# A change to a kernel

A Trainium2 kernel in raw Bass. Each change is traced through the code before it is run; then its result is given, and at the end why.

## The kernel

This version passes the check below. Parts that the changes do not touch are left out, as marked.

~~~python
import math
from contextlib import ExitStack
import concourse.bass as bass
from concourse import mybir
P = 128
F32 = mybir.dt.float32
BF16 = mybir.dt.bfloat16
F16 = mybir.dt.float16
F32R = mybir.dt.float32r
I32 = mybir.dt.int32
ALU = mybir.AluOpType
ACT = mybir.ActivationFunctionType
AX_X = mybir.AxisListType.X
RMAX = bass.bass_isa.ReduceOp.max
SILU_2MOM = 1.679177
# ... lines 16 to 19 left out
        self.turn, self.used, self.at = 0, [0] * banks, {}
# ... lines 21 to 31 left out
def graph_block_kernel(nc, A, out):
    N, D = A["x"].shape
    E = A["src"].shape[0]
    NT = -(-N // P)
    NP = NT * P
    C = D // P
    MUL = A["L0_gnn_W_up0"].shape[0]
    HID = A["L0_gnn_W_mlp2"].shape[0]
    R = A["edge_attr_8"].shape[1]
    Y = A["edge_attr_4"].shape[1]
    J = 4
# ... lines 43 to 54 stand in the diff
    HALVES = 4
    EU = HALVES * 2 * P
    EDGE_UNITS = -(-(E + GRAIN) // EU)
    assert (E // GRAIN + 1) * GRAIN + EU <= EPAD
# ... lines 59 to 62 left out
    QUANTITIES = 10
# ... lines 64 to 68 left out
    with ctx:
        def sb(name, shape, dt=F32):
            return ctx.enter_context(nc.sbuf_tensor(name, shape, dt))
        def sem(name):
            return ctx.enter_context(nc.semaphore(name))
# ... lines 74 to 76 left out
        edge_in = dram("edge_in", (EPAD, R))
# ... lines 78 to 80 left out
        ident = sb("ident", [P, P])
# ... lines 82 to 104 left out
        big_a = sb("big_a", [P, NT * NP])
        with ExitStack() as overlay:
            shid_lo = overlay.enter_context(nc.sbuf_tensor("shid_lo", [P, 2, SC, TG], F32R))
        H1 = A["L1_gnn_b1"].shape[0]
        HC = H1 // P
        GW2_FIRST = 5
# ... lines 111 to 116 stand in the diff
        k_rows = big_b[:, 0:NT * D].rearrange("p (t d) -> p t d", d=D)
        v_rows = big_b[:, NT * D:2 * NT * D].rearrange("p (t d) -> p t d", d=D)
        msg_rows = big_b[:, 0:NT * QUANTITIES * MUL].rearrange("p (t d) -> p t d", d=QUANTITIES * MUL)
# ... lines 120 to 130 stand in the diff
            w2_lo = sb_r("w2_lo", [P, 2, D])
        with ExitStack() as overlay:
            overlay.enter_context(nc.sbuf_tensor("ahead_of_z", [P, NT * D], F32R))
            z_hi = overlay.enter_context(nc.sbuf_tensor("z_hi", [P, NT, D], F32R))
        with ExitStack() as overlay:
            z2_rest = overlay.enter_context(nc.sbuf_tensor("z2_rest", [P, HC, NP], F32R))
        wide = sb("wide", [P, 5 * C * D])
        def weight(region, i):
            return region[:, i * C * D:(i + 1) * C * D].rearrange("p (c d) -> p c d", d=D)
        spare_a, spare_b = big_a[:, 2 * NT * D:], big_b[:, 2 * NT * D:]
        w_rows = {"Wk": weight(wide, 0), "Wv": weight(wide, 1), "Wl": weight(wide, 2), "Wq": weight(big_a, 0)}
        w_T = {"Wk": weight(wide, 3), "Wv": weight(wide, 4), "Wl": weight(spare_a, 0)}
        m2, m3 = weight(wide, 0), weight(wide, 1)
        mix_bias = sb("mix_bias", [P, D])
        w_up = sb("w_up", [P, 2, MUL])
# ... lines 146 to 152 stand in the diff
        w_out = sb("w_out", [P, 2, 2, MUL])
        dst_int = sb("dst_int", [P, UNITS, J], I32)
        src_int = sb("src_int", [P, UNITS, J], I32)
        edge_y = spare_b[:, 0:UNITS * J * Y].rearrange("p (u k) -> p u k", u=UNITS)
        class Space:
            def __init__(self, region):
                self.region, self.used = region, 0
            def take(self, n):
                self.used += n
                assert self.used <= self.region.shape[-1]
                return self.region[:, self.used - n:self.used]
# ... lines 164 to 174 left out
        src_low = record_space.take(UNITS * J).bitcast(I32).rearrange("p (u j) -> p u j", j=J)
        src_f = record_space.take(UNITS * J).rearrange("p (u j) -> p u j", j=J)
        records = big_a[:, C * D:C * D + REC_UNITS * J * REC].rearrange("p (u j k) -> p u j k", j=J, k=REC)
        assert C * D + REC_UNITS * J * REC <= NT * D
        table_space = Space(table[:, NP // 2:])
        node_steps = table_space.take(NT * STEPS).rearrange("p (a n) -> p a n", a=NT)
# ... lines 181 to 190 stand in the diff
        record = [edge_space2.take(2 * REC).rearrange("p (j k) -> p j k", j=2) for q in range(HALVES)]
        hot = [edge_space2.take(2 * GRAIN).rearrange("p (j n) -> p j n", j=2) for q in range(HALVES)]
        hot_y = [edge_space2.take(2 * Y * GRAIN).rearrange("p (j y n) -> p j y n", j=2, y=Y) for q in range(HALVES)]
        hot_low = [edge_space2.take(P).bitcast(BF16).rearrange("p (j n) -> p j n", j=2) for q in range(HALVES)]
        hot_step = [edge_space2.take(NT * STEPS).bitcast(BF16).rearrange("p (j a n) -> p j a n", j=2, a=NT) for q in range(HALVES)]
        block_steps = [edge_space2.take(NT * STEPS).rearrange("p (a n) -> p a n", a=NT) for k in range(2)]
        msg_stage = [edge_space2.take(3 * MUL) for k in range(2)]
        adj_stage = [edge_space2.take(NT * STEPS).rearrange("p (a n) -> p a n", a=NT) for k in range(2)]
        edge_space2.take(max(0, mlp_space.used - edge_space2.used))
        first_record = [edge_space2.take(2 * REC).rearrange("p (j k) -> p j k", j=2) for q in range(2)]
        edge_space3 = Space(big_b)
        prod = [edge_space3.take(2 * 8 * MUL).rearrange("p (j c u) -> p j c u", j=2, c=8) for q in range(HALVES)]
# ... lines 203 to 208 stand in the diff
        ring = BankRing(8)
        ring.plan([("wT", w, c) for w in ("Wk", "Wv", "Wl") for c in range(C)])
# ... lines 211 to 235 left out
        loads = {}
# ... lines 237 to 244 left out
        padding_ready = sem("padding_ready")
# ... lines 246 to 250 left out
        sender_stored = sem("sender_stored")
# ... lines 252 to 263 stand in the diff
        w4_ready = sem("w4_ready")
        hi_ready = sem("hi_ready")
        record_loaded = [sem(f"record_loaded{q}") for q in range(HALVES)]
        records_ready = sem("records_ready")
        records_stored = sem("records_stored")
        gathered = [sem(f"gathered{q}") for q in range(HALVES)]
# ... lines 270 to 456 left out
        for g, turn in enumerate(TURN_TILES):
# ... lines 458 to 543 left out
        def _(sp):
            sp.wait_ge(padding_ready, 1)
# ... lines 546 to 558 left out
            sp.dma_start(edge_in[0:E, :].rearrange("(a b) r -> a (b r)", a=split),
                         A["edge_attr_8"].rearrange("(a b) r -> a (b r)", a=split)).then_inc(loads["edge_in"], 16)
            sp.wait_ge(padding_ready, 2)
            zero_row = zeros16[0:1, :].bitcast(F32)
            for e0 in range(E, EPAD, D // 2 // R):
                n = min(D // 2 // R, EPAD - e0)
# ... lines 565 to 573 stand in the diff
                sp.dma_start(w_mlp3[half, half], A["L0_gnn_W_mlp3"]).then_inc(loads["mlp"], 16)
                sp.dma_start(w_mlp4[half, :], A["L0_gnn_W_mlp4"]).then_inc(loads["mlp"], 16)
            for k in range(2):
                sp.dma_start(w_out[:, k, :, :], A[f"L0_gnn_W_out{k}"].rearrange("(c p) v -> p c v", p=P))\
                    .then_inc(loads["mlp"], 16)
# ... lines 579 to 590 left out
                             zeros16[:, :].bitcast(F32).unsqueeze(1).to_broadcast([P, TILES - sure, D // 2])).then_inc(tokens_zeroed, 16)
            sp.wait_ge(records_ready, 1)
# ... lines 593 to 598 stand in the diff
            sp.wait_ge(records_stored, 16)
            sp.wait_ge(products_done, 8)
            first = sp.value_load(span[0:1, 0, 0:1], min_val=0, max_val=XPAD - P)
# ... lines 602 to 617 stand in the diff
                sp.dma_start(h3_slot[q][:, :, :].bitcast(F32),
                             edge_hidden[:, q % 2, :, :, x].rearrange("h t c x -> (t c) h x"))\
                    .then_inc(half_loaded[q], 16)
            def record_load(q, s, x):
                sp.wait_ge(gathered[q], s * 32)
                sp.sem_inc(loop_entered, 1)
                sp.wait_ge(hot_y_ready, s * 4 + q + 1)
                sp.wait_ge(hot_low_ready, s * 4 + q + 1)
                sp.wait_ge(step_ready, s * 4 + q + 1)
# ... lines 627 to 634 stand in the diff
                first = sp.value_load(span[0:1, 0, bass.ds(b, 1)], min_val=0, max_val=XPAD - P)
                sp.reg_mov(at, first)
                with sp.Fori(0, block_units(sp, b)) as u:
                    s = next_step(sp, step)
                    for c in range(2):
                        x0 = sp.snap(at, min_val=0, max_val=XPAD - P)
                        for q in (2 * c, 2 * c + 1):
                            hidden_load(q, s, bass.ds(x0, P))
                            record_load(q, s, bass.ds(x0, P))
                        sp.reg_add(at, at, P)
            s = next_step(sp, step)
# ... lines 646 to 652 stand in the diff
                for k in range(2):
                    sp.wait_ge(msg_stored[k], 64 * (1 + (last_block + 2 - k) // 2))
# ... lines 655 to 658 left out
            def spread(dst, name, what):
                sp.dma_start(dst, A[name].rearrange("(a d) -> a d", a=1).to_broadcast([P, A[name].shape[0]]))\
# ... lines 661 to 667 stand in the diff
                .then_inc(loads["biases"], 16)
            sp.dma_start(bias_rows[HC + SC - 1:HC + SC, 0:hidden_rows(SC - 1)],
                         flat_b1[(SC - 1) * P:SE * SF].rearrange("(c f) -> c f", c=1)).then_inc(loads["biases"], 16)
            def expert_weights(a, e, part):
                if part in (1, "1 first", "1 last"):
                    src = A["L0_ffn_W1"][bass.ds(e, 1), :, :] if not isinstance(e, int) else A["L0_ffn_W1"][e:e + 1, :, :]
                    src = src.rearrange("e (c p) f -> p (e c) f", p=P)
                    if part != "1 last":
                        sp.dma_start(ew1[a][:, 0:C // 2, :], src[:, 0:C // 2, :]).then_inc(ew1_loaded[a], 16)
                    if part != "1 first":
                        sp.dma_start(ew1[a][:, C // 2:, :], src[:, C // 2:, :]).then_inc(ew1_loaded[a], 16)
                else:
                    src = A["L0_ffn_W2"][bass.ds(e, 1), :, :] if not isinstance(e, int) else A["L0_ffn_W2"][e:e + 1, :, :]
                    src = src.rearrange("e (c p) d -> p (e c) d", p=P)
                    if part != "hi":
                        sp.dma_start(ew2_lo[a], src[:, 0:HALF, :]).then_inc(ew2_loaded[a], 16)
                    if part != "lo":
                        sp.dma_start(ew2_hi[a], src[:, HALF:FC, :]).then_inc(ew2_loaded[a], 16)
# ... lines 686 to 712 left out
            sp.dma_start(grid(big_b, a0, GW2_FIRST, D), gw2_rows[:, 0:GW2_FIRST, :]).then_inc(loads["gw1"], 16)
# ... lines 714 to 720 left out
            sp.dma_start(grid(big_b, 0, HC - GW2_FIRST, D), gw2_rows[:, GW2_FIRST:, :]).then_inc(loads["gw2_last"], 16)
# ... lines 722 to 733 left out
            sp.dma_start(grid(big_b, SHID_END, SC - 1 - SW2_FIRST, D), full_chunks[:, SW2_FIRST:, :]).then_inc(loads["sw2"], 16)
# ... lines 735 to 741 left out
            sp.wait_ge(out_stored, 16 * NT)
        @block.gpsimd
# ... lines 744 to 750 stand in the diff
            nc.gpsimd.iota(iota_nodes[:, :], [[1, NP]], base=0, channel_multiplier=0,
                           allow_small_or_imprecise_dtypes=True)
# ... lines 753 to 772 left out
            for tab, a, w in ((dst_int[:, :, :], A["dst"], 1), (src_int[:, :, :], A["src"], 1),
# ... lines 774 to 776 left out
                if q:
                    pool.dma_start(tab[0:q, FULL, :], a[FULL * U * w:(FULL * U + q * J) * w]
                                   .rearrange("(p k) -> p k", k=J * w)).then_inc(loads["edge_tables"], 16)
# ... lines 780 to 786 left out
            if rest:
                pool.dma_start(dst_groups[E // per_row:E // per_row + 1, 0:rest], A["dst"][E - rest:E].rearrange("(p k) -> p k", p=1))\
# ... lines 789 to 792 left out
            nc.gpsimd.tensor_copy(ident16[:, :], ident[:, :]).then_inc(consts_ready, 1)
# ... lines 794 to 808 stand in the diff
            def gather(q, indices):
                for j in range(2):
                    nc.gpsimd.indirect_dma_start(
                        out=sent[q][:, j, :], out_offset=None, in_=sender_table,
                        in_offset=bass.IndirectOffsetOnAxis(ap=indices[j], axis=0),
# ... lines 814 to 819 left out
            pool.sem_inc(hot_y_ready, 8)
# ... lines 821 to 824 left out
            with pool.Fori(0, NB) as b:
                with pool.Fori(0, block_units(pool, b)) as u:
                    s = next_step(pool, step)
                    for q in range(HALVES):
# ... lines 829 to 831 left out
                        pool.sem_inc(loop_entered, 1)
# ... lines 833 to 835 left out
                        pool.wait_ge(record_loaded[ahead], s * 16 + (q + 2) // HALVES * 16)
                        pool.wait_ge(products_done, s * 4 + q + 3)
                        pool.sem_inc(loop_entered, 1)
                        gather(ahead, record_senders(ahead))
            nc.gpsimd.memset(bias_rows, 0.0).then_inc(padding_ready, 1)
# ... lines 841 to 870 left out
            def tiles(start, end):
                with pool.Fori(start, end) as t:
                    pool.wait_ge(tile_transposed, t + 2)
                    pool.sem_inc(loop_entered, 1)
                    pool.dma_start(tile_rows, tokens_sorted[bass.ds(t * P + 2 * P, P), :]).then_inc(tile_loaded, 16)
                    pool.wait_ge(tile_out_ready, t + 2)
                    pool.sem_inc(loop_entered, 1)
                    pool.dma_start(mixed_sorted[bass.ds(t * P, P), :], tile_out).then_inc(tile_stored, 16)
                    pool.wait_ge(tile_stored, t * 16 + 16)
                    pool.sem_inc(tile_out_free, 1)
# ... lines 881 to 892 left out
        def _(act):
            def deviations(n, dst=rstd):
                act.wait_ge(stats_ready, n + 1)
                nc.scalar.activation(dst[:, :], meanvar[:, :, 1], ACT.Sqrt).then_inc(std_ready, 1)
# ... lines 897 to 905 left out
            for t in range(NT):
                full, free = filled(act, ("sender", t))
                nc.scalar.activation(sender_rows[:, t, :], full, ACT.Copy, scale=MUL ** -0.5).then_inc(free, 1)
# ... lines 909 to 912 left out
            nc.scalar.activation(kv_T[HD:P, :, HD:P], full[HD:P, :, HD:P], ACT.Copy, scale=N ** -0.5).then_inc(free, 1)
# ... lines 914 to 927 left out
            def spread(dst, name, what):
                act.dma_start(dst, A[name].rearrange("(a d) -> a d", a=1).to_broadcast([P, A[name].shape[0]]))\
# ... lines 930 to 950 stand in the diff
            for k in range(2):
                act.sem_inc(msg_stored[k], 64)
# ... lines 953 to 958 left out
            def block_steps_of(b, k):
                act.wait_ge(block_steps_ready, b + 1)
                act.sem_inc(loop_entered, 1)
# ... lines 962 to 970 left out
            def block_flush(i, k, s):
                act.wait_ge(scatter_done, s * 4 + HALVES + 4)
# ... lines 973 to 977 left out
            def block_store(b, k):
                act.wait_ge(msg_flushed, b + 3)
                act.sem_inc(loop_entered, 1)
                at = 0
                for g, n in enumerate((3, 2, 2, 3)):
                    act.dma_start(msg_dram[bass.ds(b * BLOCK, BLOCK), at * MUL:(at + n) * MUL],
                                  msg_stage[k][g * GRAIN:g * GRAIN + BLOCK, 0:n * MUL]).then_inc(msg_stored[k], 16)
# ... lines 985 to 1008 left out
            act.sem_inc(loop_entered, 1)
# ... lines 1010 to 1015 left out
            def messages(t):
# ... lines 1017 to 1019 left out
                nc.scalar.activation(msg_T[:, t % 2, 0:D], full, ACT.Copy, scale=alpha).then_inc(free, 1)
# ... lines 1021 to 1054 left out
            def tile_T_half(n):
                act.wait_ge(tile_transposed, n)
                for c in range(C // 2, C):
                    last = nc.scalar.activation(tile_T[:, c, :], tile_psum(c), ACT.Identity,
                                                scale=ln_g[:, c, :], bias=ln_b[:, c, :])
                last.then_inc(tile_T_half_ready, 1)
            act.wait_ge(tiles_ready, 1)
            act.sem_inc(gelu_done, UP_BANKS)
# ... lines 1063 to 1083 left out
            for t in range(NT + 1):
                if t < NT:
                    root(t)
                if t:
                    act.wait_ge(ln_ready[3], t)
                    nc.scalar.activation(z_hi[:, t - 1, :], xn2_rows[:, t - 1, :], ACT.Copy, scale=dinv[:, t - 1:t]).then_inc(z_ready, 1)
# ... lines 1090 to 1094 left out
            def sums(t):
# ... lines 1096 to 1098 left out
                nc.scalar.activation(ah_rows[:, t % 2, :], full, ACT.Copy, scale=dinv[:, t:t + 1]).then_inc(free, 1)
# ... lines 1100 to 1112 left out
            for t in range(NT):
                full, _ = filled(act, ("y2", t))
                nc.scalar.activation(z2_hi[:, t, :], full, ACT.Copy, scale=dinv[:, t:t + 1]).then_inc(z_ready, 1)
# ... lines 1116 to 1136 left out
            for c in range(C):
                full, free = filled(act, ("m5", c))
                nc.scalar.activation(m5[:, c, :], full, ACT.Copy, scale=k_scale[:, c:c + 1]).then_inc(free, 1)
# ... lines 1140 to 1156 left out
            def sw2_leading(g, j):
# ... lines 1158 to 1164 left out
                nc.scalar.activation(w2_hi[0:r, j % 2, :], sw2[j][0:r, :], ACT.Copy, scale=hidden_w[0:r, j:j + 1]).then_inc(sw2_hi_ready, 1)
# ... lines 1166 to 1185 left out
        def _(dve):
            steps = [0]
            def settle(ins):
                steps[0] += 1
                ins.then_inc(dve_step, 1)
                dve.wait_ge(dve_step, steps[0])
            def layer_norm(src, dst, n):
# ... lines 1193 to 1205 left out
                for t in range(NT):
                    nc.vector.tensor_scalar(dst[:, t, :], src[:, t, :], meanvar[:, t, 0:1], rstd[:, t:t + 1],
                                            ALU.subtract, ALU.mult).then_inc(ln_ready[n], 1)
# ... lines 1209 to 1257 left out
            nc.vector.tensor_tensor(drawn[:, :, :, Y + 1], src_f, drawn[:, :, :, Y], ALU.subtract).then_inc(records_ready, 1)
            dve.wait_ge(loads["mix_b"], 64)
            for t in range(NT):
                for w, b, dst in (("Wk", "bk", k_rows), ("Wv", "bv", v_rows)):
                    full, free = filled(dve, (w, t))
                    nc.vector.tensor_tensor(dst[:, t, :], full, b_row[b][:, :], ALU.add).then_inc(free, 1)
            full, free = filled(dve, ("mix_bias",))
            nc.vector.tensor_tensor(mix_bias[:, :], full, b_row["bl"][:, :], ALU.add).then_inc(free, 1)
            drained(dve, ("mix_bias",))
            for t in range(NT):
# ... lines 1268 to 1303 stand in the diff
            dve.sem_inc(adj_turned, 2)
# ... lines 1305 to 1400 left out
            for t in range(NT + 1):
                if t >= 4:
                    add_router_bias(t - 4)
                if t < NT:
# ... lines 1405 to 1407 left out
                    nc.vector.tensor_tensor(v, full[:, MUL:].rearrange("p (m u) -> p m u", m=3), v, ALU.add).then_inc(free, 1)
                    drained(dve, ("conv", t))
                    numbers[t] = moments(x_rows[:, t, :], t, True)
                if t:
                    inverse_roots(t - 1, numbers[t - 1], 2)
                    nc.vector.tensor_scalar(hx_rows[:, t - 1, :], x_rows[:, t - 1, :], meanvar[:, t - 1, 0:1], ln_root[:, t - 1, 1:2],
                                            ALU.subtract, ALU.mult).then_inc(ln_ready[2], 1)
# ... lines 1415 to 1425 left out
            nc.vector.tensor_tensor(gap[:, :], top_val[:, :, 1], top_val[:, :, 0], ALU.subtract).then_inc(gap_ready, 1)
# ... lines 1427 to 1476 left out
            def hidden_rest(t, f):
                dve.wait_ge(gelu_done, t * FC + f + UP_BANKS + 1)
                nc.vector.tensor_tensor(hid_lo[:, f % HID_SLOTS, :], hid[:, f % HID_SLOTS, :], hid_hi[:, f % HID_SLOTS, :].bitcast(F32),
                                        ALU.subtract).then_inc(hid_split, 1)
            def w2_rest(t, a, f):
                w2 = w2_chunk(a, f)
                dve.wait_ge(w2_hi_ready, t * FC + f + 1)
                nc.vector.tensor_tensor(w2_lo[:, f % 2, :], w2, w2_hi[:, f % 2, :].bitcast(F32), ALU.subtract).then_inc(w2_split, 1)
# ... lines 1485 to 1492 left out
            def z_rest(t):
                dve.wait_ge(z_ready, t + 1)
                nc.vector.scalar_tensor_tensor(z_lo[:, t, :], xn2_rows[:, t, :], dinv[:, t:t + 1], z_hi[:, t, :].bitcast(F32),
                                               ALU.mult, ALU.subtract).then_inc(z_split, 1)
            dve.sem_inc(tile_out_ready, 1)
            tile_transposed_out(1)
            dve.sem_inc(tile_out_free, 1)
            with dve.Fori(0, EX // 2) as i:
                bounds = expert_bounds(dve, i)
                for a in range(2):
                    with dve.Fori(bounds[a], bounds[a + 1]) as t:
# ... lines 1504 to 1512 left out
                        nc.vector.tensor_copy(tile_out, psum[:, Y_BANK, :]).then_inc(tile_out_ready, 1)
            for t in range(NT + 1):
# ... lines 1515 to 1518 left out
                if t:
                    u = t - 1
                    inverse_roots(u, numbers[u])
                    nc.vector.tensor_scalar(xn2_rows[:, u, :], x_rows[:, u, :], meanvar[:, u, 0:1], ln_root[:, u, 0:1],
                                            ALU.subtract, ALU.mult).then_inc(ln_ready[3], 1)
# ... lines 1524 to 1526 left out
            for t in range(NT):
                full, free = filled(dve, ("y2", t))
                dve.wait_ge(z_ready, NT + t + 1)
                nc.vector.scalar_tensor_tensor(z2_lo(t), full.rearrange("p (c n) -> p c n", c=C), dinv[:, t:t + 1],
                                               z2_hi[:, t, :].bitcast(F32).rearrange("p (c n) -> p c n", c=C),
                                               ALU.mult, ALU.subtract).then_inc(free, 1)
# ... lines 1533 to 1548 left out
            def queries(t):
                full, free = filled(dve, ("q", t))
                settle(nc.vector.tensor_reduce(q_max[:, :], heads(full), AX_X, ALU.max))
                nc.vector.tensor_tensor(heads(q_rows[:, t, :]), heads(full), q_max[:, :].unsqueeze(2).to_broadcast([P, HEADS, HD]),
                                        ALU.subtract).then_inc(free, 1)
# ... lines 1554 to 1596 left out
            def routing():
                full, free = filled(dve, ("route",))
                settle(nc.vector.tensor_reduce(route_f[:, 0:1], full[0:1, 0:PARTS], AX_X, ALU.max))
                nc.vector.tensor_scalar(route[:, :], full[0:1, 0:PARTS], route_f[:, 0:1], None, ALU.subtract).then_inc(free, 1)
# ... lines 1601 to 1635 left out
            def sw2_rest(g, j):
                r = hidden_rows(j)
                dve.wait_ge(sw2_hi_ready, g * SC + j + 1)
                nc.vector.scalar_tensor_tensor(w2_lo[0:r, j % 2, :], sw2[j][0:r, :], hidden_w[0:r, j:j + 1],
                                               w2_hi[0:r, j % 2, :].bitcast(F32), ALU.mult, ALU.subtract).then_inc(sw2_split, 1)
            for key in ffn_order():
# ... lines 1642 to 1650 left out
                elif key[0] == "up":
# ... lines 1652 to 1654 left out
                    nc.vector.tensor_tensor(shid_lo[0:r, g % 2, j, 0:n], shid_full[0:r, j % SHID_SLOTS, 0:n],
                                            shid_hi[0:r, g % 2, j, 0:n].bitcast(F32), ALU.subtract).then_inc(shid_split, 1)
# ... lines 1657 to 1667 left out
        def _(pe):
# ... lines 1669 to 1704 left out
            for c in range(C):
                for t in range(NT):
                    r = slice(0, rows(t))
                    last = nc.tensor.matmul(out_b[:, c * P:c * P + P], v_rows[r, t, c * P:c * P + P],
# ... lines 1709 to 1716 stand in the diff
            for c in range(C):
                drained(pe, ("m2", c))
# ... lines 1719 to 1732 left out
            for t in range(NT):
                out_b, full = claim(pe, ("mix", t))
                for c in range(C):
                    last = nc.tensor.matmul(out_b, xn_T[:, c, tile_cols[t]], m3[:, c, :], start=(c == 0), stop=(c == C - 1))
# ... lines 1737 to 1765 stand in the diff
                    last = nc.tensor.matmul(tile_w[q % 2][:, j, :], h3_slot[q][:, j, :], w4_lo[:, :], start=False, stop=True)
                last.then_inc(weights_done, 1)
            pe.sem_inc(weights_done, 8)
            pe.sem_inc(scatter_done, 8)
            pe.wait_ge(padding_ready, 2)
# ... lines 1771 to 1777 left out
            def block_work(b, k):
# ... lines 1779 to 1783 left out
                with pe.Fori(0, units) as u:
                    s = next_step(pe, step)
                    for q in range(HALVES):
                        ahead = (q + 2) % HALVES
                        pe.wait_ge(products_done, s * 4 + q + 5)
                        pe.wait_ge(half_loaded[ahead], s * 16 + (q + 2) // HALVES * 16)
# ... lines 1790 to 1903 left out
            pe.sem_inc(chunk_used, HID_SLOTS)
            with pe.Fori(0, EX // 2) as i:
                bounds = expert_bounds(pe, i)
                for a in range(2):
                    lo, hi = bounds[a:a + 2]
                    pe.wait_ge(ew1_loaded[a], i * 32 + 32)
                    pe.sem_inc(loop_entered, 1)
# ... lines 1911 to 2115 left out
~~~

## The check

Each version is built for the chip and then run in the instruction-level simulator with its race detector on. The run must end, and the outputs must be finite and agree with the reference within bounds. A version can fail by a data race, a semaphore race, a deadlock, NaN or inf, wrong values, a read of memory that it has not written, or a refusal by the build. The simulator fills memory that was never written with NaN and refuses most reads of bytes that still belong to an earlier tile.

## Change 1, to the kernel above

~~~diff
--- before.py
+++ after.py
@@ -43,12 +43,13 @@
     U = J * P
     UNITS = -(-E // U)
     FULL = E // U
-    PAIRS = 3
-    TURNS = -(-UNITS // (2 * PAIRS))
-    EPAD = TURNS * 2 * PAIRS * U
+    RING = 3
+    TURN_UNITS = 4
+    TURNS = -(-UNITS // TURN_UNITS)
+    EPAD = TURNS * TURN_UNITS * U
     XPAD = EPAD // J
     REC = 8
-    REC_UNITS = TURNS * 2 * PAIRS
+    REC_UNITS = TURNS * TURN_UNITS
     GRAIN, BLOCK = 32, 28
     NB = -(-N // BLOCK)
     assert NB % 2 == 1 and (NB - 1) * BLOCK + GRAIN <= NP
@@ -111,6 +112,8 @@
         with ExitStack() as overlay:
             overlay.enter_context(nc.sbuf_tensor("ahead_of_z2", [P, (HC - GW2_FIRST) * D], F32R))
             z2_hi = overlay.enter_context(nc.sbuf_tensor("z2_hi", [P, NT, D], F32R))
+        with ExitStack() as overlay:
+            h3_parts = overlay.enter_context(nc.sbuf_tensor("h3_parts", [P, RING, 2, 2, TURN_UNITS * P], F32R))
         big_b = sb("big_b", [P, NT * NP])
         ln_rows = big_a[:, 0:NT * D].rearrange("p (t d) -> p t d", d=D)
         sender_rows = big_a[:, NT * D:2 * NT * D].rearrange("p (t d) -> p t d", d=D)
@@ -120,11 +123,12 @@
         with ExitStack() as overlay:
             def sb_r(name, shape):
                 return overlay.enter_context(nc.sbuf_tensor(name, shape, F32R))
-            h3_parts = [sb_r(f"h3_parts{a}", [P, 2, 2, 2 * P]) for a in range(PAIRS)]
+            H3_OUT = RING * 2 * TURN_UNITS * P
+            sb_r("ahead_of_slots", [P, H3_OUT])
             h3_slot = [sb_r(f"h3_slot{q}", [P, 2, P]) for q in range(HALVES)]
             w4_hi = sb_r("w4_hi", [P, 4 * MUL])
             w4_lo = sb_r("w4_lo", [P, 4 * MUL])
-            OVERLAY = 2 * PAIRS * 4 * P + HALVES * 2 * P + 2 * 4 * MUL
+            OVERLAY = H3_OUT + HALVES * 2 * P + 2 * 4 * MUL
             W2_HI = A["L0_ffn_W1"].shape[2] // P // 2 * D
             sb_r("ahead_of_w2", [P, 2 * W2_HI - OVERLAY])
             w2_hi = sb_r("w2_hi", [P, 2, D])
@@ -146,7 +150,6 @@
         bq_col = sb("bq_col", [P, C])
         b_row = {n: sb(f"{n}_row", [P, D]) for n in ("bk", "bv", "bl")}
         kv_T = sb("kv_T", [P, C, P])
-        w_mlp1 = sb("w_mlp1", [J * R, 2, 2 * HID])
         w_mlp2 = sb("w_mlp2", [P, P])
         w_mlp3 = sb("w_mlp3", [P, P])
         w_mlp4 = sb("w_mlp4", [P, 4 * MUL])
@@ -181,10 +184,12 @@
         block_base = table_space.take(NB)
         span = table_space.take(2 * NB)[0:1, :].bitcast(I32).rearrange("p (k b) -> p k b", k=2)
         mlp_space = Space(wide[:, OVERLAY:])
-        ea_slot = [mlp_space.take(2 * J * R).rearrange("p (h k) -> p h k", h=2) for a in range(PAIRS)]
-        ea_T = [mlp_space.take(2 * P)[0:J * R, :] for a in range(PAIRS)]
-        h_slot = [mlp_space.take(4 * P) for a in range(PAIRS)]
-        h3_out = [mlp_space.take(4 * P) for a in range(PAIRS)]
+        ea_slot = [mlp_space.take(TURN_UNITS * J * R).rearrange("p (u k) -> p u k", u=TURN_UNITS) for a in range(RING)]
+        ea_T = [mlp_space.take(P) for a in range(RING)]
+        w_mlp1 = mlp_space.take(2 * 2 * 2 * HID).rearrange("p (w q m) -> p w q m", w=2, q=2)
+        mlp_space2 = Space(big_b[:, RING * 4 * TURN_UNITS * P:(NT - 1) * QUANTITIES * MUL])
+        h_slot = [mlp_space2.take(2 * TURN_UNITS * P).rearrange("p (k x) -> p k x", k=2) for a in range(RING)]
+        h3_out = [wide[:, a * 2 * TURN_UNITS * P:(a + 1) * 2 * TURN_UNITS * P].rearrange("p (q x) -> p q x", q=2) for a in range(RING)]
         edge_space = Space(xn_T[:, :, :].rearrange("p c n -> p (c n)")[:, 2 * D:])
         sent = [edge_space.take(2 * D).rearrange("p (j d) -> p j d", j=2) for q in range(HALVES)]
         edge_space2 = Space(wide[:, OVERLAY:])
@@ -203,6 +208,11 @@
         msg_T = wide[:, 0:4 * D].rearrange("p (k n) -> p k n", k=2)
         assert edge_space.used <= C * NP - 2 * D and max(mlp_space.used, edge_space2.used) <= 5 * C * D - OVERLAY
         psum = ctx.enter_context(nc.psum_tensor("psum", [P, 8, 512], F32))
+        halves = [slice(0, HID), slice(HID, 2 * HID)]
+        def layer_banks(n):
+            return psum[:, n % RING * 2:n % RING * 2 + 2, :]
+        def ea_bank(n):
+            return psum[:, 6 + n % 2, 0:P]
         msg_psum = [psum[:, k, 0:3 * MUL] for k in range(2)]
         adj_psum = [psum[:, 2 + k, 0:NT * STEPS] for k in range(2)]
         tile_w = [psum[:, 4 + 2 * q:6 + 2 * q, :] for q in range(2)]
@@ -252,12 +262,12 @@
         reach_ready = sem("reach_ready")
         reach_max_ready = sem("reach_max_ready")
         span_ready = sem("span_ready")
-        ea_loaded = [sem(f"ea_loaded{a}") for a in range(PAIRS)]
-        ea_transposed = [sem(f"ea_transposed{a}") for a in range(PAIRS)]
+        ea_loaded = [sem(f"ea_loaded{a}") for a in range(RING)]
+        ea_transposed = sem("ea_transposed")
         ea_T_ready = sem("ea_T_ready")
-        layer_done = [sem(f"layer_done{a}") for a in range(PAIRS)]
-        silu_done = [sem(f"silu_done{a}") for a in range(PAIRS)]
-        h3_stored = [sem(f"h3_stored{a}") for a in range(PAIRS)]
+        layer_done = [sem(f"layer_done{k}") for k in range(3)]
+        silu_done = [sem(f"silu_done{k}") for k in range(3)]
+        h3_stored = [sem(f"h3_stored{a}") for a in range(RING)]
         first_records_loaded = sem("first_records_loaded")
         h3_split = sem("h3_split")
         half_loaded = [sem(f"half_loaded{q}") for q in range(HALVES)]
@@ -565,9 +575,6 @@
                 sp.dma_start(edge_in[e0:e0 + n, :].rearrange("(a b) r -> a (b r)", a=1), zero_row[:, 0:n * R])\
                     .then_inc(loads["edge_in"], 16)
             sp.wait_ge(padding_ready, 3)
-            for j in range(J):
-                sp.dma_start(w_mlp1[R * j:R * j + R, j // 2, HID * (j % 2):HID * (j % 2) + HID], A["L0_gnn_W_mlp1"])\
-                    .then_inc(loads["mlp"], 16)
             for j in range(2):
                 half = slice(HID * j, HID * j + HID)
                 sp.dma_start(w_mlp2[half, half], A["L0_gnn_W_mlp2"]).then_inc(loads["mlp"], 16)
@@ -593,6 +600,12 @@
             record_rows = edge_records.rearrange("(x j) k -> x (j k)", j=J)
             sp.dma_start(record_rows.rearrange("(u p) k -> p u k", p=P),
                          records.rearrange("p u j k -> p u (j k)")).then_inc(records_stored, 16)
+            sp.wait_ge(padding_ready, 4)
+            for u in range(TURN_UNITS):
+                for j in range(J):
+                    row = (u * J + j) * R
+                    sp.dma_start(w_mlp1[row:row + R, u % 2, j // 2, HID * (j % 2):HID * (j % 2) + HID], A["L0_gnn_W_mlp1"])\
+                        .then_inc(loads["mlp"], 16)
             def record_cols(q):
                 return slice(q % 2 * 2 * REC, (q % 2 + 1) * 2 * REC)
             sp.wait_ge(span_ready, 1)
@@ -602,16 +615,14 @@
             for q in range(2):
                 sp.dma_start(first_record[q].rearrange("p j k -> p (j k)"),
                              record_rows[bass.ds(first, P), record_cols(q)]).then_inc(first_records_loaded, 16)
-            for a in range(PAIRS):
-                sp.sem_inc(h3_stored[a], 32)
             hidden_cols = edge_hidden.rearrange("h q t c x -> h c (q t) x")
-            with sp.Fori(0, TURNS) as i:
-                for a in range(PAIRS):
-                    sp.wait_ge(h3_split, i * PAIRS + a + 4)
-                    for h in range(2):
-                        sp.dma_start(hidden_cols[h, :, :, bass.ds(i * (2 * PAIRS * P) + 2 * a * P, 2 * P)],
-                                     h3_parts[a][h * HID:(h + 1) * HID, :, :, :].rearrange("p q t x -> p (q t) x").bitcast(F32))\
-                            .then_inc(h3_stored[a], 16)
+            for n in range(TURNS):
+                a = n % RING
+                sp.wait_ge(h3_split, n + 1)
+                for h in range(2):
+                    sp.dma_start(hidden_cols[h, :, :, n * TURN_UNITS * P:(n + 1) * TURN_UNITS * P],
+                                 h3_parts[h * HID:(h + 1) * HID, a, :, :, :].rearrange("p q t x -> p (q t) x").bitcast(F32))\
+                        .then_inc(h3_stored[a], 16)
             def hidden_load(q, s, x):
                 sp.wait_ge(weights_done, s * 4 + q + 1)
                 sp.sem_inc(loop_entered, 1)
@@ -627,8 +638,8 @@
                 sp.sem_inc(loop_entered, 1)
                 sp.dma_start(record[q].rearrange("p j k -> p (j k)"),
                              record_rows[x, record_cols(q)]).then_inc(record_loaded[q], 16)
-            for a in range(PAIRS):
-                sp.wait_ge(h3_stored[a], 32 + TURNS * 32)
+            for a in range(RING):
+                sp.wait_ge(h3_stored[a], len(range(a, TURNS, RING)) * 32)
             step = step_counter(sp, "sp_step")
             at = sp.alloc_register("sp_at")
             with sp.Fori(0, NB) as b:
@@ -646,7 +657,7 @@
             for q in range(2):
                 hidden_load(q, s, slice(0, P))
                 record_load(q, s, slice(0, P))
-            sp.wait_ge(padding_ready, 4)
+            sp.wait_ge(padding_ready, 5)
             sp.wait_ge(msg_flushed, NB + 2)
             for t in range(NT):
                 last_block = min((t * P + P - 1) // BLOCK, NB - 1)
@@ -661,7 +672,7 @@
                     .then_inc(loads[what], 16)
             filled(sp, ("routersT",))
             sp.dma_start(expert_b2[:, :], A["L0_ffn_b2"]).then_inc(loads["expert_b2"], 16)
-            sp.wait_ge(padding_ready, 5)
+            sp.wait_ge(padding_ready, 6)
             sp.dma_start(bias_rows[0:HC, :], A["L1_gnn_b1"].rearrange("(c f) -> c f", f=P)).then_inc(loads["biases"], 16)
             flat_b1 = A["L1_ffn_b1"].rearrange("e f -> (e f)")
             sp.dma_start(bias_rows[HC:HC + SC - 1, :], flat_b1[0:(SC - 1) * P].rearrange("(c f) -> c f", f=P))\
@@ -744,7 +755,6 @@
         def _(pool):
             nc.gpsimd.memset(x_rows[:, NT - 1, :], 0.0).then_inc(padding_ready, 1)
             nc.gpsimd.memset(zeros16[:, :], 0.0).then_inc(padding_ready, 1)
-            nc.gpsimd.memset(w_mlp1[:, :, :], 0.0)
             nc.gpsimd.memset(w_mlp2[:, :], 0.0)
             nc.gpsimd.memset(w_mlp3[:, :], 0.0).then_inc(padding_ready, 1)
             nc.gpsimd.memset(ident[:, :], 0.0).then_inc(ident_zeroed, 1)
@@ -794,15 +804,16 @@
             pool.wait_ge(reach_ready, 1)
             nc.gpsimd.partition_all_reduce(reach_all, reach, P, RMAX).then_inc(reach_max_ready, 1)
             pool.wait_ge(loads["edge_in"], 16 * (1 + PAD_DMAS))
-            with pool.Fori(0, TURNS) as i:
-                for a in range(PAIRS):
-                    pool.wait_ge(ea_transposed[a], i + 1)
-                    pool.dma_start(ea_slot[a][:, :, :], edge_in.rearrange("(u p j) r -> u p (j r)", p=P, j=J)
-                                 [bass.ds(i * (2 * PAIRS) + 2 * a, 2), :, :].rearrange("u p k -> p u k"))\
-                        .then_inc(ea_loaded[a], 16)
+            pool.wait_ge(ea_transposed, RING)
+            nc.gpsimd.memset(w_mlp1, 0.0).then_inc(padding_ready, 1)
+            for n in range(TURNS):
+                pool.wait_ge(ea_transposed, max(RING, n + 1))
+                pool.dma_start(ea_slot[n % RING][:, :, :], edge_in.rearrange("(u p j) r -> u p (j r)", p=P, j=J)
+                               [n * TURN_UNITS:(n + 1) * TURN_UNITS, :, :].rearrange("u p k -> p u k"))\
+                    .then_inc(ea_loaded[n % RING], 16)
             pool.wait_ge(records_ready, 1)
             nc.gpsimd.memset(msg_rows[P - GRAIN:P, NT - 1, :], 0.0).then_inc(padding_ready, 1)
-            pool.wait_ge(padding_ready, 4)
+            pool.wait_ge(padding_ready, 5)
             pool.wait_ge(sender_stored, 16)
             pool.wait_ge(span_ready, 1)
             pool.wait_ge(products_done, 8)
@@ -930,21 +941,23 @@
                     .then_inc(loads[what], 16)
             spread(router_bias[:, :], "L0_ffn_b_r", "router_bias")
             spread(b_row["bl"][:, :], "L1_gnn_b2", "router_bias")
-            for a in range(PAIRS):
-                act.sem_inc(silu_done[a], 3)
-            with act.Fori(0, TURNS) as i:
-                for layer in range(3):
-                    for a in range(PAIRS):
-                        act.wait_ge(layer_done[a], i * 3 + layer + 4)
-                        dst = h_slot[a][:, :]
-                        src = psum[:, 2 * a + 1, :]
-                        if layer == 2:
-                            act.wait_ge(h3_split, i * PAIRS + a + 1)
-                            dst = h3_out[a]
-                        scale = R ** -0.5 if layer == 0 else SILU_2MOM * HID ** -0.5
-                        nc.scalar.activation(dst, src, ACT.Silu, scale=scale).then_inc(silu_done[a], 1)
+            def silu(layer, n):
+                if not 0 <= n < TURNS:
+                    return
+                act.wait_ge(layer_done[layer], n + 1)
+                dst = h_slot[n % RING]
+                if layer == 2:
+                    dst = h3_out[n % RING]
+                    if n >= RING:
+                        act.wait_ge(h3_split, n - RING + 1)
+                scale = R ** -0.5 if layer == 0 else SILU_2MOM * HID ** -0.5
+                nc.scalar.activation(dst, layer_banks(n), ACT.Silu, scale=scale).then_inc(silu_done[layer], 1)
+            for n in range(TURNS + 2):
+                silu(2, n - 2)
+                silu(1, n - 1)
+                silu(0, n)
             act.wait_ge(span_ready, 1)
-            act.wait_ge(h3_split, PAIRS * (1 + TURNS))
+            act.wait_ge(h3_split, TURNS)
             act.sem_inc(step_ready, 8)
             act.sem_inc(msg_flushed, 2)
             act.sem_inc(adj_flushed, 2)
@@ -1268,36 +1281,34 @@
                 settle(nc.vector.tensor_tensor(x_rows[:, t, :], x_rows[:, t, :], mix_bias[:, :], ALU.add))
                 full, free = filled(dve, ("mix", t))
                 nc.vector.tensor_tensor(x_rows[:, t, :], full, x_rows[:, t, :], ALU.add).then_inc(free, 1)
-            dve.wait_ge(loads["mlp"], 16 * (J + 8))
+            dve.wait_ge(loads["mlp"], 16 * (TURN_UNITS * J + 8))
             settle(nc.vector.tensor_copy(w4_hi[:, :], w_mlp4[:, :]))
             nc.vector.tensor_tensor(w4_lo[:, :], w_mlp4[:, :], w4_hi[:, :].bitcast(F32), ALU.subtract).then_inc(w4_ready, 1)
-            def edge_inputs(a, turn, layers):
-                dve.wait_ge(ea_transposed[a], turn + 2)
-                dve.wait_ge(layer_done[a], layers)
-                nc.vector.tensor_copy(ea_T[a][:, :], psum[0:J * R, 2 * a, 0:2 * P]).then_inc(ea_T_ready, 1)
-            def split_hidden(a, turn, layers):
-                dve.wait_ge(silu_done[a], layers)
-                dve.wait_ge(h3_stored[a], turn * 32 + 32)
-                out_pair = h3_out[a].rearrange("p (q x) -> p q x", q=2)
-                settle_turn(nc.vector.tensor_copy(h3_parts[a][:, :, 0, :], out_pair), a, turn)
-                nc.vector.tensor_tensor(h3_parts[a][:, :, 1, :], out_pair, h3_parts[a][:, :, 0, :].bitcast(F32), ALU.subtract)\
+            def edge_inputs(n):
+                dve.wait_ge(ea_transposed, RING + n + 1)
+                if n >= RING:
+                    dve.wait_ge(layer_done[0], n - RING + 1)
+                nc.vector.tensor_copy(ea_T[n % RING], ea_bank(n)).then_inc(ea_T_ready, 1)
+            def split_hidden(n):
+                a = n % RING
+                dve.wait_ge(silu_done[2], n + 1)
+                if n >= RING:
+                    dve.wait_ge(h3_stored[a], n // RING * 32)
+                nc.vector.tensor_copy(h3_parts[:, a, :, 0, :], h3_out[a]).then_inc(hi_ready, 1)
+                dve.wait_ge(hi_ready, n + 1)
+                nc.vector.tensor_tensor(h3_parts[:, a, :, 1, :], h3_out[a], h3_parts[:, a, :, 0, :].bitcast(F32), ALU.subtract)\
                     .then_inc(h3_split, 1)
-            def settle_turn(ins, a, turn):
-                ins.then_inc(hi_ready, 1)
-                dve.wait_ge(hi_ready, turn * PAIRS + a + 1)
             dve.sem_inc(hot_low_ready, 8)
             dve.sem_inc(products_done, 8)
-            for a in range(PAIRS):
-                dve.sem_inc(h3_split, 1)
-                edge_inputs(a, 0, 1)
-            with dve.Fori(0, TURNS - 1) as i:
-                for a in range(PAIRS):
-                    edge_inputs(a, i + 1, i * 3 + 4)
-                for a in range(PAIRS):
-                    split_hidden(a, i, i * 3 + 6)
-            for a in range(PAIRS):
-                split_hidden(a, TURNS - 1, (TURNS - 1) * 3 + 6)
-            dve.wait_ge(h3_split, PAIRS * (1 + TURNS))
+            edge_inputs(0)
+            for n in range(TURNS):
+                if n + 1 < TURNS:
+                    edge_inputs(n + 1)
+                if n >= 2:
+                    split_hidden(n - 2)
+            for n in range(TURNS - 2, TURNS):
+                split_hidden(n)
+            dve.wait_ge(h3_split, TURNS)
             dve.wait_ge(records_stored, 16)
             nc.vector.memset(adj_stage[1], 0.0)
             settle(nc.vector.memset(adj_T[:, :, N // BLOCK * BLOCK:], 0.0))
@@ -1709,8 +1720,7 @@
                                             k_rows[r, t, c * P:c * P + P], start=(t == 0), stop=(t == NT - 1))
             last.then_inc(full, 1)
             drained(pe, ("kvT",))
-            for a in range(PAIRS):
-                pe.sem_inc(ea_transposed[a], 1)
+            pe.sem_inc(ea_transposed, RING)
             for c in range(C):
                 out_b, full = claim(pe, ("m2", c))
                 nc.tensor.matmul(out_b, kv_T[:, c, :], w_T["Wl"][:, c, :], start=True, stop=True).then_inc(full, 1)
@@ -1737,29 +1747,56 @@
                 last.then_inc(full, 1)
             for b in range(8):
                 pe.wait_ge(bank_free[b], before_edges[b])
-            pe.wait_ge(loads["mlp"], 16 * (J + 8))
-            for a in range(PAIRS):
-                pe.sem_inc(layer_done[a], 3)
-            with pe.Fori(0, TURNS) as i:
-                for a in range(PAIRS):
-                    pe.wait_ge(ea_loaded[a], i * 16 + 16)
-                    pe.wait_ge(silu_done[a], i * 3 + 3)
-                    for h in range(2):
-                        last = nc.tensor.transpose(psum[0:J * R, 2 * a, h * P:h * P + P], ea_slot[a][:, h, :], ident[:, :])
-                    last.then_inc(ea_transposed[a], 1)
-                for a in range(PAIRS):
-                    pe.wait_ge(ea_T_ready, i * PAIRS + a + 1)
+            pe.wait_ge(loads["mlp"], 16 * (TURN_UNITS * J + 8))
+            def edge_inputs(n):
+                if n >= TURNS:
+                    return
+                pe.wait_ge(ea_loaded[n % RING], n // RING * 16 + 16)
+                if n >= 2:
+                    pe.wait_ge(ea_T_ready, n - 1)
+                for u in range(TURN_UNITS):
+                    last = nc.tensor.matmul(ea_bank(n)[u * J * R:(u + 1) * J * R, :], ea_slot[n % RING][:, u, :], ident[:, :],
+                                            start=True, stop=True)
+                last.then_inc(ea_transposed, 1)
+            def layer_1(n):
+                if not 0 <= n < TURNS:
+                    return
+                pe.wait_ge(ea_T_ready, n + 1)
+                if n >= RING:
+                    pe.wait_ge(silu_done[2], n - RING + 1)
+                for w in range(2):
                     for q in range(2):
-                        last = nc.tensor.matmul(psum[:, 2 * a + 1, q * 2 * P:(q + 1) * 2 * P], w_mlp1[:, q, :], ea_T[a][:, :],
-                                                start=True, stop=True)
-                    last.then_inc(layer_done[a], 1)
-                for layer, w in ((1, w_mlp2), (2, w_mlp3)):
-                    for a in range(PAIRS):
-                        pe.wait_ge(silu_done[a], i * 3 + 3 + layer)
-                        nc.tensor.matmul(psum[:, 2 * a + 1, :], w[:, :], h_slot[a][:, :], start=True, stop=True)\
-                            .then_inc(layer_done[a], 1)
-            for a in range(PAIRS):
-                pe.wait_ge(silu_done[a], 3 + 3 * TURNS)
+                        for k in range(2):
+                            part = slice(k * 2 * J * R, (k + 1) * 2 * J * R)
+                            last = nc.tensor.matmul(layer_banks(n)[:, k, (q * 2 + w) * P:(q * 2 + w + 1) * P], w_mlp1[part, w, q, :],
+                                                    ea_T[n % RING][part, :], start=True, stop=True)
+                last.then_inc(layer_done[0], 1)
+            def layer_2(n):
+                if not 0 <= n < TURNS:
+                    return
+                pe.wait_ge(silu_done[0], n + 1)
+                for q, h in ((0, 0), (1, 1), (1, 0), (0, 1)):
+                    rows_of, out_of = halves[h], halves[q]
+                    hidden = h_slot[n % RING].rearrange("p k (q x) -> p k q x", q=2)[rows_of, :, q, :]
+                    last = nc.tensor.matmul(layer_banks(n)[out_of, h, :].rearrange("p (k x) -> p k x", k=2),
+                                            w_mlp2[rows_of, rows_of], hidden, start=True, stop=True)
+                last.then_inc(layer_done[1], 1)
+            def layer_3(n):
+                if not 0 <= n < TURNS:
+                    return
+                pe.wait_ge(silu_done[1], n + 1)
+                for q, h in ((0, 0), (1, 1), (1, 0), (0, 1)):
+                    rows_of, out_of = halves[q], halves[h]
+                    last = nc.tensor.matmul(layer_banks(n)[out_of, q, :], w_mlp3[rows_of, rows_of], h_slot[n % RING][rows_of, h, :],
+                                            start=True, stop=True)
+                last.then_inc(layer_done[2], 1)
+            edge_inputs(0)
+            for n in range(TURNS + 2):
+                edge_inputs(n + 1)
+                layer_3(n - 2)
+                layer_2(n - 1)
+                layer_1(n)
+            pe.wait_ge(silu_done[2], TURNS)
             def tile_weights(q):
                 for j in range(2):
                     nc.tensor.matmul(tile_w[q % 2][:, j, :], h3_slot[q][:, j, :], w4_hi[:, :], start=True, stop=False)
~~~

### Trace

1. Hunks in order.
 - Constants: `PAIRS` becomes `RING = 3`, `TURN_UNITS = 4`; the formulas of `TURNS`, `EPAD` and `REC_UNITS` change.
 - `h3_parts` becomes one F32R tensor overlaid on the start of `big_b`; `ahead_of_slots` holds its old place under `wide`.
 - `w_mlp1` moves into `mlp_space`; `h_slot` to `mlp_space2` (`big_b`); `h3_out` to the start of `wide`.
 - `layer_banks` (banks 0-5) and `ea_bank` (6, 7) are added.
 - `ea_transposed` becomes one semaphore; `layer_done` and `silu_done` are per layer.
 - SP: `w_mlp1` loads move behind `padding_ready` 4; the store loop is unrolled; later padding waits shift by one.
 - Pool: the `w_mlp1` memset moves; the loads are unrolled.
 - ACT, DVE, PE: the MLP becomes a skewed static pipeline.

2. Sizes. `D` splits as `MUL` plus `3*MUL`, and `4*MUL` fills a 512-word bank, so `MUL` = 128, `D` = 512. `w_mlp2` is `[P, P]` with two halves, so `HID` = 64. The name `edge_attr_8` and the layout suggest `R` = 8, so `J*R` = 32 and four units fill 128 partitions. `H3_OUT` = 3*2*4*128 = 3072; the old `2 * PAIRS * 4 * P` is also 3072, so `OVERLAY` stays 5120 and `h3_slot`, `w4_hi`, `w2_hi` keep their offsets.

3. Does the new padding keep `assert (E // GRAIN + 1) * GRAIN + EU <= EPAD`? `EU` = 1024 and a turn is 2048 edges. It holds only if the last turn leaves about 1024 edges spare; before, a turn was 3072. `E` is not printed. This stays open as a residual build risk, with nothing showing that it fails.

4. `big_b` layout. `h3_parts` takes 3*2*2*512 = 6144 words; `h_slot` takes 3*1024, ending at 9216. `spare_b` starts at `2*NT*D`, and being non-empty needs NP > 1024, hence NT >= 9 and a start of at least 9216. So `edge_y` is not touched. The bound `(NT - 1) * QUANTITIES * MUL` is at least 10240, so `take` fits, and Pool's memset of `msg_rows[P - GRAIN:P, NT - 1, :]` starts past `h_slot`. The old tenants `k_rows` and `v_rows` are last read by the PE ahead of `drained(pe, ("kvT",))`; ACT's first `h_slot` write waits on `layer_done[0]`, a later PE matmul. That order holds, since the TensorE page of the Trainium skill says matmuls complete in program order.

5. `h3_out` covers `wide[:, 0:3072]`, which is `m2` and part of `m3`. Can ACT overwrite `m3` while `mix` reads it? `silu(2, 0)` waits `layer_done[2]` >= 1, incremented by `layer_3(0)`, after every `mix` matmul on the PE. Closed.

6. `w_mlp1` lies at words 768-1279 of `mlp_space`, over old `Wl`/`Wk` columns. Pool does `pool.wait_ge(ea_transposed, RING)`, which the PE meets only after kvT is drained, then the memset makes `padding_ready` 4. SP waits 4 and issues 16 loads. Total for `mlp`: 16 + 6 + 2 = 24, matching `16 * (TURN_UNITS * J + 8)`. Other users of `mlp` are in omitted lines, if any. Padding increments run x_rows 1, zeros 2, mlp3 3, mlp1 4, msg_rows 5, bias 6; the shifted waits 5 and 6 agree.

7. Does that new dependence close a cycle? SP waits `records_ready` (DVE, before the mix), then padding 4, which needs Pool past `reach_ready` and `edge_in`, and the PE past kvT. None of the printed steps among these needs SP's later lines. DVE and PE then wait on `mlp`, already issued. `products_done` 8 comes from DVE after that wait; SP reaches its own wait on it later. No cycle.

8. Transposes. `nc.tensor.matmul(ea_bank(n)[u * J * R:(u + 1) * J * R, :], ea_slot...[:, u, :], ident` gives [32, 128] at partitions 0, 32, 64, 96. The TensorE page allows column tiles at those four starts, and the PSUM page lets different column tiles share a bank. Each quadrant has its own zero region, so `start=True` is harmless. Identity times data keeps values, and all of `ea_slot` is loaded.

9. Layer 1. `part` is rows 0-63 or 64-127, `k` picks the bank: row tile 0 writes bank 0 of the pair, row tile 1 bank 1. Unordered writes from different row tiles of one tiling mode into one bank and quadrant would collide, so this pairing matters. Weights with index `w` are nonzero only for units `2k + w`, zero elsewhere by the memset, so columns `(q*2 + w)*P` hold that unit alone. No column accumulates.

10. Layer 2: `rows_of = halves[h]` writes bank `h`; layer 3: `rows_of = halves[q]` writes bank `q`. The row-tile and bank pairing again holds in all four orders. The moving view is [64, 2, 256] and the output [64, 2, 256]. After layer 2, partitions are (q, m), bank h, columns units 0-3; after layer 3, partitions (h, m), bank q. That is the layout `h3_parts[h * HID...]` stores: [64, 4, 512] into x from n*512. `XPAD` = TURNS*512 agrees.

11. Trips by hand. PE: inputs 0; n=0: inputs 1, L1(0); n=1: inputs 2 (`ea_T_ready` 1), L2(0), L1(1); n=2: inputs 3 (`ea_T_ready` 2), L3(0), L2(1), L1(2); n=3: inputs 4, L3(1), L2(2), L1(3), needing `ea_T_ready` 4 and `silu_done[2]` 1. DVE at n=2 copies input 3 (waits `ea_transposed` 7, `layer_done[0]` 1), then split 0. ACT at n=2 runs silu(2,0), (1,1), (0,2). `silu(2,3)` needs `h3_split` 1, already given. Tail: n = TURNS+1 runs L3(TURNS-1); DVE splits the last two. All waits can be met.

12. Reuse. Pool's load 3 into slot 0 waits `ea_transposed` 4 = RING + first transpose. `ea_T[0]` at n=3 waits L1(0). Bank 6 at n=2 waits copy 0. `h_slot[0]` at n=3: L1(3) waited `silu_done[2]` 1, hence L3(0). Stores: split 3 waits `h3_stored[0]` 32, both DMAs whole, and store 3 cannot begin earlier, so no foreign increment meets the wait.

13. After the phase, could `adj_stage[1]` overwrite `w_mlp1`? DVE waits `h3_split` TURNS first, past every layer. `prod` over `h3_parts` follows `half_loaded`, which follows SP's final `h3_stored` waits. `first_record` sits past both spaces through the `max` take.

14. Weighing: no printed line yields a race, cycle, stale read or wrong layout. The riskiest new access is row-tiled matmuls sharing a bank pair, closed by `layer_banks(n)[out_of, h, :]` with `rows_of = halves[h]`, one row tile per bank. The residue is the unprinted `E` against the padding assert. The forecast is a pass.

Verdict before the run: it passes the check (chance of passing: 77 in 100).

### Result

The version passed the check. It also gave the right result on a Trainium2 chip.

## Why change 1 passed

A near version failed with a data race:

~~~text
RaceCondition: Single-core race (core 0)
WRITE(src_int) without proper synchronization with prior op WRITE(src_int) which is Pool instruction #673, but this WRITE is only synchronized with Pool instructions through #670. The current op is SDMA packets on HWDGE queue of SP (qSPDynamicHW) engines 0,1,2,3,4,5,6,7 (#527 on engine 0).
Prior Instruction I-875 :  PL Memset out=[dt.float32@src_int_set+128:[[324, 24], [1, 128]]] mode=Const constant=0  update:S[padding_ready]++1
[cut]
~~~

From that version to this one:

~~~diff
--- before.py
+++ after.py
@@ -658,5 +658,5 @@
                 hidden_load(q, s, slice(0, P))
                 record_load(q, s, slice(0, P))
-            sp.wait_ge(padding_ready, 4)
+            sp.wait_ge(padding_ready, 5)
             sp.wait_ge(msg_flushed, NB + 2)
             for t in range(NT):
@@ -673,5 +673,5 @@
             filled(sp, ("routersT",))
             sp.dma_start(expert_b2[:, :], A["L0_ffn_b2"]).then_inc(loads["expert_b2"], 16)
-            sp.wait_ge(padding_ready, 5)
+            sp.wait_ge(padding_ready, 6)
             sp.dma_start(bias_rows[0:HC, :], A["L1_gnn_b1"].rearrange("(c f) -> c f", f=P)).then_inc(loads["biases"], 16)
             flat_b1 = A["L1_ffn_b1"].rearrange("e f -> (e f)")
~~~

The place that could most easily break is a count that other lines depend on. Moving `nc.gpsimd.memset(w_mlp1, 0.0).then_inc(padding_ready, 1)` makes it Pool's fourth increment. The memset of `msg_rows` becomes the fifth and `nc.gpsimd.memset(bias_rows, 0.0)` the sixth. To name the same increment as before, every later threshold must rise by one, and `sp.wait_ge(padding_ready, 6)` before the `bias_rows` loads does so.

The near version kept 5 there. The fifth increment, from `msg_rows`, then let SP past while the `bias_rows` memset could still be unfinished. Its message names a Pool `Memset` of `src_int` that updates `padding_ready`, racing with a DMA on SP's queue. That DMA is likely one of the `bias_rows` loads, and `bias_rows` is likely a view of `src_int`; its definition is left out. In the kernel before the change, the same wait for 5 was right, since only five increments existed.

The rule comes from the code, and the message bears it out: a counting wait covers only as many increments as it names.

The other new risk is row tiles in one PSUM bank. The PSUM page says different row tiles may not access one bank at the same time. Layer 1 gives `part` `k` bank `k`, layer 2 `rows_of = halves[h]` bank `h`, and layer 3 `halves[q]` bank `q`. No run without that pairing is shown.

The trace in hindsight. Step 6 decided it: it listed the six `padding_ready` increments and matched the waits of 5 and 6, which is the near version's fault exactly. The final step ranked the row-tiled matmuls as riskiest instead, which steps 9 and 10 had closed.

Step 2 guessed `R` from a name and `MUL` from a bank's size, and step 3 left the padding assert open; the build's acceptance settles it. The message's row step of 324, if it is `UNITS * J` of `src_int`, gives 81 units, 21 turns and `EPAD` 43008 against at most 42528 needed.

To carry over. When a change inserts an increment into a semaphore that counts unlike events, list every increment in order and raise each later threshold, including waits far from the edited block.
